# A change to a kernel

A Trainium2 kernel in raw Bass. Each change is traced through the code before it is run; then its result is given, and at the end why.

## The inputs

The reference program's inputs, by name, type and shape:

~~~text
x: float32 [6250, 256]
src: int32 [106250]
dst: int32 [106250]
edge_attr_16: float32 [106250, 16]
edge_attr_4: float32 [106250, 4]
edge_attr_64: float32 [106250, 64]
L0_gnn_W_up0: float32 [64, 64]
L0_gnn_W_up1: float32 [64, 64]
L0_gnn_M1: float32 [16, 64]
L0_gnn_M2: float32 [64, 64]
L0_gnn_M3: float32 [64, 64]
L0_gnn_M4: float32 [64, 256]
L0_gnn_W_lin0: float32 [64, 64]
L0_gnn_W_lin1: float32 [64, 64]
L0_gnn_Wsc0: float32 [64, 64]
L0_gnn_Wsc1: float32 [64, 64]
L0_gnn_Wc0: float32 [64, 5]
L0_gnn_Wc1: float32 [64, 4]
L0_gnn_WB0: float32 [64, 64]
L0_gnn_WB1: float32 [64, 64]
L0_gnn_gamma0: float32 [64]
L0_gnn_beta0: float32 [64]
L0_gnn_gamma1: float32 [64]
L1_gnn_W_src: float32 [256, 256]
L1_gnn_gamma: float32 [256]
L1_gnn_beta: float32 [256]
L2_gnn_W: float32 [256, 256]
L2_gnn_W_e: float32 [64, 256]
L2_gnn_att_src: float32 [8, 32]
L2_gnn_att_dst: float32 [8, 32]
L2_gnn_att_edge: float32 [8, 32]
L2_gnn_bias: float32 [256]
L2_gnn_gamma: float32 [256]
L2_gnn_beta: float32 [256]
L3_gnn_W: float32 [256, 256]
L3_gnn_att_src: float32 [8, 32]
L3_gnn_att_dst: float32 [8, 32]
L3_gnn_bias: float32 [256]
L3_gnn_gamma: float32 [256]
L3_gnn_beta: float32 [256]
~~~

## The kernel

This version passes the check below. Parts that the changes do not touch are left out, as marked.

~~~python
from contextlib import ExitStack
import numpy as np
import concourse.bass as bass
from concourse import mybir
F32 = mybir.dt.float32
BF16 = mybir.dt.bfloat16
I32 = mybir.dt.int32
ALU = mybir.AluOpType
ACT = mybir.ActivationFunctionType
AX = mybir.AxisListType
DVE = mybir.EngineType.DVE
PE = mybir.EngineType.PE
ds = bass.ds
P = 128
N, E, D = 6250, 106250, 256
NT = 49
# ... lines 17 to 21 left out
ST = ET + NT
Z = 7
SP_ = Z * P
C = 64
H, CH = 8, 32
HW = CH + 1
TW = H * HW
G = 7
# ... lines 30 to 34 left out
U = 16
NB = ST // U
U2 = 10
NB2 = ST // U2
UC = 8
NBC = ST // UC
EU = 10
LW = 4 * P + 1
HD = 2 * H * (U + 1) + P + 1
class Count:
    def __init__(self, sem):
        self.sem, self.base, self.n = sem, 0, 0
    def inc(self, ins, by=1):
        ins.then_inc(self.sem, by)
        self.n += by
        return ins
    def value(self):
        return self.base + self.n
# ... lines 53 to 55 left out
    es = ExitStack()
# ... lines 57 to 106 left out
def reach(eng, sem, value):
    if not isinstance(value, int) or value > 0:
        eng.wait_ge(sem, value)
class Net:
    pass
def tiles(ap):
    return ap.rearrange("(t p) f -> p t f", p=P)
def wide(t):
    return t.rearrange("p a d -> p (a d)")
def prepare(nc, k):
    names = ["ld", "pd", "fill", "pool", "lf", "cnt", "c", "tile", "step", "gx", "gs", "f", "tr", "ev", "mt", "me", "ms",
             "ml", "nx", "pn", "sc", "sl", "st", "hd", "v", "ct", "cv", "e0", "e1", "w0", "w1", "d"]
    es, s = scope(nc, ["prep_" + n for n in names],
                  [("prep_" + n, k.gathered.pop()) for n in ("gd", "gr", "g0", "g1")])
    with es:
        S = {n: s["prep_" + n] for n in names + ["gd", "gr", "g0", "g1"]}
        def sb(name, shape, dt=F32):
            return es.enter_context(nc.sbuf_tensor("prep_" + name, shape, dt))
# ... lines 125 to 173 left out
        block = es.enter_context(nc.Block())
# ... lines 175 to 224 left out
        def _(g):
# ... lines 226 to 245 left out
            for m in range(Z):
                at = bass.IndirectOffsetOnAxis(ap=ti[:, m:m + 1], axis=0)
                g.indirect_dma_start(dsti[:, m, :], None, k.dst_tab, at).then_inc(S["gd"], 16)
            for m in range(Z):
                at = bass.IndirectOffsetOnAxis(ap=ti[:, m:m + 1], axis=0)
                g.indirect_dma_start(srci[:, m, :], None, k.src_tab, at).then_inc(S["gr"], 16)
            g.wait_ge(S["d"], 16 * 6)
            for m in range(Z):
                b = m % 2
                at = bass.IndirectOffsetOnAxis(ap=ti[:, m:m + 1], axis=0)
# ... lines 256 to 260 left out
        def _(a):
            for m in range(Z):
                b = m % 2
                a.wait_ge(S[f"g{b}"], 32 * (m // 2 + 1))
                a.dma_start(k.rbf_steps[m * P:(m + 1) * P, :], extra[b][:, :]).then_inc(S[f"e{b}"], 16)
                a.dma_start(k.sh_steps[m * P:(m + 1) * P, :], extrs[b][:, :]).then_inc(S[f"e{b}"], 16)
            a.wait_ge(S["e0"], 32 * 4)
            a.wait_ge(S["e1"], 32 * 3)
        @block.tensor
        def _(pe):
# ... lines 271 to 283 left out
            nc.tensor.transpose(ps[1][0:4 * Z, 0:P], meta[:, :, :].rearrange("p a m -> p (a m)"), k.ident[:, :]
                                ).then_inc(S["tr"], 1)
            pe.wait_ge(S["mt"], 2)
            nc.tensor.transpose(ps[6][0:2 * Z, 0:P], meta2[:, :, :].rearrange("p a m -> p (a m)"), k.ident[:, :]
                                ).then_inc(S["tr"], 1)
            pe.wait_ge(S["ct"], 2)
            nc.tensor.transpose(ps[7][0:1, 0:NB], ct[:, :], k.ident[0:NB, 0:NB]).then_inc(S["tr"], 1)
            nc.tensor.transpose(ps[7][:, 64:64 + NB], usew[:, :], k.ident[0:NB, 0:NB]).then_inc(S["tr"], 1)
        @block.vector
        def _(v):
            c = Count(S["v"])
            def step(ins):
                c.inc(ins)
                v.wait_ge(c.sem, c.value())
# ... lines 298 to 309 left out
            nc.vector.tensor_reduce(cnt[:, :], cmp[:, :, :], AX.X, ALU.add).then_inc(S["cnt"], 1)
# ... lines 311 to 349 left out
            v.wait_ge(S["tr"], 1)
            c.inc(nc.vector.tensor_copy(k.src_of[:, 0:4 * P], ps[2][:, 0:4 * P]))
            c.inc(nc.vector.tensor_copy(k.src_of[:, 4 * P:Z * P], ps[3][:, 0:3 * P]))
            v.wait_ge(S["tr"], 2)
            c.inc(nc.vector.tensor_copy(k.dst_in[:, 0:4 * P], ps[4][:, 0:4 * P]))
            c.inc(nc.vector.tensor_copy(k.dst_in[:, 4 * P:Z * P], ps[5][:, 0:3 * P]))
            v.wait_ge(S["tr"], 3)
# ... lines 357 to 375 left out
            v.wait_ge(S["tr"], 4)
            nc.vector.tensor_copy(metaT2[:, :], ps[6][0:2 * Z, 0:P]).then_inc(S["me"], 1)
            K = U + 1
# ... lines 379 to 393 left out
            v.wait_ge(S["tr"], 6)
# ... lines 395 to 399 left out
def row_stats(nc, k, tag):
    es, s = scope(nc, [tag + n for n in ("st", "ag", "ep", "sq", "rc")])
    with es:
# ... lines 403 to 405 left out
        block = es.enter_context(nc.Block())
        @block.vector
        def _(v):
# ... lines 409 to 415 left out
            v.wait_ge(s[tag + "sq"], 1)
# ... lines 417 to 422 left out
        def _(a):
            a.wait_ge(s[tag + "ep"], 1)
            nc.scalar.activation(std[:, :], k.rstd[:, :], ACT.Sqrt).then_inc(s[tag + "sq"], 1)
def project(nc, k, tag, load_weights, weight_loads, outputs, width, split=False, att=None, self_score=False):
    names = ["w", "h", "tr", "ht", "mm", "o", "sum", "fold", "st0", "st1", "kp", "sc"]
    es, s = scope(nc, [tag + n for n in names])
    with es:
        S = {n: s[tag + n] for n in names}
        def sb(name, shape, dt=F32):
            return es.enter_context(nc.sbuf_tensor(tag + name, shape, dt))
# ... lines 433 to 443 left out
        psT = es.enter_context(nc.psum_tensor(tag + "psT", [P, 2, 512], F32))
        psO = es.enter_context(nc.psum_tensor(tag + "psO", [P, 2, 512], F32))
        block = es.enter_context(nc.Block())
# ... lines 447 to 449 left out
            def _(g):
                g.memset(w[:, :, :], 0.0).then_inc(S["fold"], 1)
# ... lines 452 to 467 left out
        def _(a):
# ... lines 469 to 479 left out
            def evacuate(t, b):
# ... lines 481 to 484 left out
                if split:
# ... lines 486 to 488 left out
                    nc.scalar.activation(ov[:, 1], pv[:, 1], ACT.Copy).then_inc(S["o"], 1)
                else:
                    nc.scalar.activation(o[:, b, :], psO[:, b, 0:ow], ACT.Copy).then_inc(S["o"], 1)
# ... lines 492 to 497 left out
        def _(pe):
# ... lines 499 to 501 left out
            def turn(t, b):
                pe.wait_ge(S["h"], t + 1)
                reach(pe, S["ht"], t - 1)
                for q in range(2):
                    ins = nc.tensor.transpose(psT[:, b, q * P:(q + 1) * P], h[:, b, q * P:(q + 1) * P], k.ident[:, :])
                ins.then_inc(S["tr"], 1)
            def multiply(t, b):
                pe.wait_ge(S["ht"], t + 1)
                reach(pe, S["o"], t - 1)
                for q in range(2):
                    if split:
                        ins = nc.tensor.matmul(psO[:, b, q * D:(q + 1) * D], hT[:, b, q, :], w[:, q, :],
                                               start=True, stop=True)
                    else:
                        ins = nc.tensor.matmul(psO[:, b, 0:ow], hT[:, b, q, :], w[:, q, :],
                                               start=(q == 0), stop=(q == 1))
                ins.then_inc(S["mm"], 1)
# ... lines 519 to 524 left out
        def _(v):
            if att:
# ... lines 527 to 536 left out
                for q in range(2):
                    def total(out, a):
                        nc.vector.tensor_reduce(out, prod[:, q, a, :].rearrange("p (h c) -> p h c", c=CH),
                                                AX.X, ALU.add).then_inc(S["fold"], 1)
# ... lines 541 to 543 left out
            def copy(t, b):
                v.wait_ge(S["tr"], t + 1)
                reach(v, S["mm"], t - 1)
                nc.vector.tensor_copy(hT[:, b, :, :].rearrange("p q c -> p (q c)"),
                                      psT[:, b, 0:2 * P]).then_inc(S["ht"], 1)
# ... lines 549 to 556 left out
            if att:
                c = Count(S["sc"])
                def step(ins):
                    c.inc(ins)
                    v.wait_ge(c.sem, c.value())
# ... lines 562 to 572 left out
def aggregate(nc, k, tag, w_e, att_edge):
    names = ["idx0", "idx1", "idx2", "idx3", "sel", "off", "mm", "acc", "cl", "go", "deg", "w", "wz", "v", "lf0", "lf1", "lf2", "lf3", "ft", "fe", "em",
             "ev", "es0", "es1", "es2", "es3"]
    es, s = scope(nc, [tag + n for n in names], [(tag + n, k.gathered.pop()) for n in ("gat0", "gat1", "gat2", "gat3")])
    with es:
        S = {n: s[tag + n] for n in names + ["gat0", "gat1", "gat2", "gat3"]}
        def sb(name, shape, dt=F32):
            return es.enter_context(nc.sbuf_tensor(tag + name, shape, dt))
        W = D + 1
        idx = [sb(f"idx{b}", [P, U2], I32) for b in range(4)]
        rows = [sb(f"rows{b}", [P, U2, W]) for b in range(4)]
# ... lines 584 to 594 left out
        block = es.enter_context(nc.Block())
        f_sem, e_sem = [S[f"lf{b}"] for b in range(4)], [S[f"es{b}"] for b in range(4)]
        parts = ((0, 3), (3, EU // 2))
# ... lines 598 to 608 left out
        def _(sp):
# ... lines 610 to 612 left out
            def load(t, b, i, left):
                if later(i):
                    sp.wait_ge(r_sem[b], i * per)
                sp.dma_start(idx[b][:, :], k.src_of[:, ds(t * U2, U2)]).then_inc(i_sem[b], 16)
                if left and later(i):
                    sp.wait_ge(S["ft"], t - 3)
                if left == EU:
                    sp.dma_start(f[b][:, :, :], tiles(k.attr[ds(t * (EU * P), EU * P), :])).then_inc(f_sem[b], 16)
                elif left:
                    sp.dma_start(f[b][0:LE, 0, :], k.attr[FT * P:E, :]).then_inc(f_sem[b], 16)
            eras(sp, load)
        @block.gpsimd
        def _(g):
            def gather(t, b, i):
                g.wait_ge(i_sem[b], i * 16 + 16)
                if later(i):
                    g.wait_ge(S["mm"], (t - 3) * U2)
                g.sem_inc(S["go"], 1)
                for u in range(U2):
                    g.indirect_dma_start(rows[b][:, u, 0:D], None, k.table,
                                         bass.IndirectOffsetOnAxis(ap=idx[b][:, u:u + 1], axis=0)
                                         ).then_inc(r_sem[b], 16)
            fours(g, NB2, gather)
        @block.tensor
        def _(pe):
            def turn(t, b, i):
                pe.wait_ge(f_sem[b], i * 16 + 16)
                reach(pe, S["fe"], t)
                for n in range(EU // 2):
                    m = 0 if n < 3 else 1
                    ins = nc.tensor.transpose(psF[:, m, (n - 3 * m) * P:(n - 3 * m + 1) * P],
                                              f[b][:, 2 * n:2 * n + 2, :].rearrange("p u f -> p (u f)"), k.ident[:, :])
                ins.then_inc(S["ft"], 1)
# ... lines 646 to 652 left out
            def multiply(t, b, i, left):
                if left:
                    turn(t, b, i)
                pe.wait_ge(S["sel"], t + 1)
                pe.wait_ge(r_sem[b], i * per + per)
                for u in range(U2):
                    if later(i) or b * U2 + u >= 4:
                        pe.wait_ge(S["acc"], t * U2 + (u - 3))
                    nc.tensor.matmul(psA[:, (b * U2 + u) % 4, 0:W], sel[b % 2][:, u, :], rows[b][:, u, :], start=True,
                                     stop=True).then_inc(S["mm"], 1)
                if left:
                    attribute(t, b, i)
# ... lines 665 to 668 left out
        def _(a):
            def leave(t, b, i, left):
# ... lines 671 to 674 left out
                for m, (n0, n1) in enumerate(parts):
                    ins = nc.scalar.activation(fT[:, b, n0:n1, :].rearrange("p n e -> p (n e)"),
                                               psF[:, m, 0:(n1 - n0) * P], ACT.Copy)
# ... lines 678 to 681 left out
                for m, (n0, n1) in enumerate(parts):
                    ins = nc.scalar.activation(res[:, b, n0:n1, :].rearrange("p n e -> p (n e)"),
                                               psS[:, m, 0:(n1 - n0) * P], ACT.Copy)
                ins.then_inc(S["ev"], 1)
                a.wait_ge(S["ev"], t + 1)
                n = EU if left == EU else 2
                a.dma_start(k.edge_tab[ds(t * EU, n), :].rearrange("(n r) (h e) -> (r h) n e", r=2, h=H),
                            res[:, b, 0:n // 2, :]).then_inc(e_sem[b], 16)
            def one_hot(t, b, i):
                reach(a, S["mm"], (t - 1) * U2)
                for u in range(U2):
                    ins = nc.scalar.activation(sel[b % 2][:, u, :], k.iota[:, :], ACT.Abs, bias=k.dst_in[:, ds(t * U2 + u, 1)],
                                               scale=-1.0)
                ins.then_inc(S["off"], 1)
                a.wait_ge(S["off"], t + 1)
# ... lines 697 to 704 stand in the diff
        @block.vector
        def _(v):
            for b in range(4):
                nc.vector.memset(rows[b][:, :, D:], 1.0).then_inc(S["cl"], 1)
            nc.vector.memset(k.acc[:, :, :], 0.0).then_inc(S["cl"], 1)
            nc.vector.memset(V[:, :], 0.0).then_inc(S["wz"], 1)
            v.wait_ge(S["w"], 48)
            nc.vector.tensor_tensor(we[:, :], we[:, :], av[:, :], ALU.mult).then_inc(S["wz"], 1)
            v.wait_ge(S["wz"], 2)
            nc.vector.tensor_reduce(fold[:, :], we[:, :].rearrange("p (h c) -> p h c", c=CH), AX.X, ALU.add
# ... lines 715 to 719 left out
            def add(t, b, i):
                _, at = nc.values_load_multi_w_load_instructions(
                    k.node_tile[0:1, ds(t * U2, U2)], engines=[DVE], min_val=0, max_val=NT - 1,
                    skip_runtime_bounds_check_because="made in prepare() from counts of at most NT - 1")
                for u in range(U2):
                    v.wait_ge(S["mm"], t * U2 + (u + 1))
                    if u == 0 and isinstance(t, int) and t == 0:
                        v.wait_ge(S["cl"], 5)
                    else:
                        v.wait_ge(S["acc"], t * U2 + u)
                    to = wide(k.acc[:, ds(at[u], 1), :])
                    nc.vector.tensor_tensor(to, to, psA[:, (b * U2 + u) % 4, 0:W], ALU.add).then_inc(S["acc"], 1)
            pairs(v, NB2, add)
            v.wait_ge(S["acc"], ST)
            nc.vector.tensor_copy(k.deg[:, :], k.acc[:, :, D]).then_inc(S["deg"], 1)
            v.wait_ge(S["deg"], 1)
def convolve(nc, k, tag):
    names = ["idx0", "idx1", "lr0", "lr1", "ls0", "ls1", "w", "wf", "sel", "sk", "msg", "mm", "acc",
             "rt", "rx", "m1", "a1", "m2", "a2", "m3", "a3", "tp", "cl", "go"]
    es, s = scope(nc, [tag + n for n in names], [(tag + "gat0", k.gathered.pop()), (tag + "gat1", k.gathered.pop())])
    QB = UC // 2
    EC = QB * P
    with es:
        S = {n: s[tag + n] for n in names + ["gat0", "gat1"]}
        def sb(name, shape, dt=F32):
            return es.enter_context(nc.sbuf_tensor(tag + name, shape, dt))
        def pt(name, shape):
            return es.enter_context(nc.psum_tensor(tag + name, shape, F32))
# ... lines 748 to 750 left out
        rows = [sb(f"rows{b}", [P, UC, D]) for b in range(2)]
# ... lines 752 to 763 left out
        psT = pt("psT", [P, 2, 2, 512])
        psA = pt("psA", [P, 2, 2, D])
        block = es.enter_context(nc.Block())
# ... lines 767 to 782 left out
        def _(sp):
# ... lines 784 to 790 left out
            def load(t, b, i):
                if later(i):
                    sp.wait_ge(g_sem[b], i * (16 * UC))
                sp.dma_start(idx[b][:, :], k.src_of[:, ds(t * UC, UC)]).then_inc(i_sem[b], 16)
                if later(i):
                    sp.wait_ge(S["sk"], (t - 1) * QB)
                sp.dma_start(sh[b][:, :, :], k.sh_steps[ds(t * UC, UC), :].rearrange("t (e f) -> e t f", f=4)
                             ).then_inc(ls_sem[b], 16)
# ... lines 799 to 814 left out
        def _(a):
            def stage(q, t, b):
                n, free = (("rt", "m1"), ("m1", "m2"), ("m2", "m3"), ("m3", None))[q]
                a.wait_ge(S[n], t + 1)
                if free is not None:
                    reach(a, S[free], t - 1)
                else:
                    reach(a, S["tp"], (t - 1) * QB)
                to = (rT, r1, r2, r3)[q][b]
                nc.scalar.activation(to[:, :], psM[0:32, b, :] if q == 0 else psM[:, b, :],
                                     ACT.Copy if q == 0 else ACT.Silu).then_inc(S[("rx", "a1", "a2", "a3")[q]], 1)
# ... lines 826 to 862 left out
        def _(pe):
            pe.wait_ge(S["w"], 16 * 8)
            pe.wait_ge(S["wf"], 4)
            def turn(t, b, i):
                pe.wait_ge(lr_sem[b], i * 16 + 16)
                reach(pe, S["a3"], t - 1)
                for n in range(QB):
                    ins = nc.tensor.transpose(psM[0:32, b, n * P:(n + 1) * P],
                                              rbf[b][:, 2 * n:2 * n + 2, :].rearrange("p u f -> p (u f)"),
                                              k.ident[:, :])
                ins.then_inc(S["rt"], 1)
# ... lines 874 to 877 left out
            def last_layer(t, b, q):
# ... lines 879 to 881 left out
                for u in range(2):
                    half = slice(u * C, u * C + C)
# ... lines 884 to 886 left out
            def multiply(t, b, q):
# ... lines 888 to 900 left out
            turn(0, 0, 0)
            turn(1, 1, 0)
# ... lines 903 to 907 left out
            turn(2, 0, 1)
            last_layer(0, 0, 0)
            last_layer(0, 0, 1)
            def body(t, b, i):
                for q in range(QB):
                    if q == 1 and is_one(t + 1):
                        layer(3, t + 1, 1 - b)
                    if q == 1 and is_one(t + 2):
                        layer(1, t + 2, b)
                    if q == 3 and is_one(t + 2):
# ... lines 918 to 928 stand in the diff
            nc.vector.memset(k.acc[:, :, 0:D], 0.0).then_inc(S["cl"], 1)
            v.wait_ge(S["w"], 16 * 8)
            inv3 = float(1.0 / np.sqrt(np.float32(3.0)))
            nc.vector.tensor_scalar(m4[:, 3 * C:], m4[:, 3 * C:], inv3, None, ALU.mult).then_inc(S["wf"], 1)
            def select(t, b, i):
                reach(v, S["sk"], (t - 1) * QB)
                nc.vector.tensor_tensor(sel[b][:, :, :], k.iota[:, :].unsqueeze(1).broadcast_to([P, UC, P]),
                                        k.dst_in[:, ds(t * UC, UC)].unsqueeze(2).broadcast_to([P, UC, P]),
                                        ALU.is_equal).then_inc(S["sel"], 1)
            def products(t, b, i, q):
# ... lines 939 to 942 left out
                x = rows[b][:, 2 * q:2 * q + 2, :].rearrange("p u (k c) -> p u k c", c=C)
                tp = psT[:, q % 2, :, 0:D].rearrange("p u (k c) -> p u k c", c=C)
                nc.vector.tensor_tensor(prod[:, q % 2, :, 0:8:7, :], tp[:, :, 0:2, :],
                                        x[:, :, 0:1, :].broadcast_to([P, 2, 2, C]), ALU.mult)
                for u in range(2):
                    ins = nc.vector.tensor_tensor(
                        prod[:, q % 2, u, 1:7, :].rearrange("p (k x) c -> p k x c", k=2),
                        tp[:, u, 2:4, :].unsqueeze(2).broadcast_to([P, 2, 3, C]),
                        x[:, u, 1:4, :].unsqueeze(1).broadcast_to([P, 2, 3, C]), ALU.mult)
                ins.then_inc(S["msg"], 1)
            def tiles_of(at, n):
                return nc.values_load_multi_w_load_instructions(
                    k.node_tile[0:1, ds(at, n)], engines=[DVE], min_val=0, max_val=NT - 1,
                    skip_runtime_bounds_check_because="made in prepare() from counts of at most NT - 1")[1]
            def add(t, q, at):
                v.wait_ge(S["mm"], t * UC + (2 * q + 2))
                for u in range(2):
                    if isinstance(t, int) and t * UC + 2 * q + u == 0:
                        v.wait_ge(S["cl"], 1)
                    else:
                        v.wait_ge(S["acc"], t * UC + (2 * q + u))
                    to = wide(k.acc[:, ds(at[u], 1), 0:D])
                    nc.vector.tensor_tensor(to, to, psA[:, q % 2, u, :], ALU.add).then_inc(S["acc"], 1)
            select(0, 0, 0)
            products(0, 0, 0, 0)
            def body(t, b, i):
                first = isinstance(t, int) and t == 0
                at = [None, None, *tiles_of(0, UC - 2)] if first else tiles_of(t * UC - 2, UC)
                for q in range(QB):
                    if q == 2 and is_one(t + 1):
                        select(t + 1, 1 - b, i + b)
                    if q < QB - 1:
                        products(t, b, i, q + 1)
                    elif is_one(t + 1):
                        products(t + 1, 1 - b, i + b, 0)
                    if q:
                        add(t, q - 1, at[2 * q:2 * q + 2])
                    elif not first:
                        add(t - 1, QB - 1, at[0:2])
            batches(v, body)
# ... lines 983 to 1119 stand in the diff
    with es:
        S = {n: s[tag + n] for n in names}
        def sb(name, shape):
            return es.enter_context(nc.sbuf_tensor(tag + name, shape, F32))
        gamma = sb("gamma", [P, D])
        beta = sb("beta", [P, D])
        mean = sb("mean", [P, D])
        scale = sb("scale", [P, D])
        std = sb("std", [P, D])
        h = sb("h", [P, 2, G, D])
        sq = sb("sq", [P, 2, G, D])
        tt = sb("tt", [P, 2, G, D])
        rdeg = sb("rdeg", [P, NT])
        ps = es.enter_context(nc.psum_tensor(tag + "ps", [P, 2, 512], F32))
        block = es.enter_context(nc.Block())
        def group(t):
            return k.acc[:, t * G:(t + 1) * G, 0:D]
        def row(t):
            return k.acc[:, t, 0:D]
        def each(vector):
            return vector.unsqueeze(1).broadcast_to([P, G, vector.shape[1]])
        @block.sync
        def _(sp):
            for dst, parts in ((gamma, gammas), (beta, betas)):
                for off, a in parts:
                    sp.dma_start(dst[:, off:off + a.shape[0]], a.partition_broadcast(P)).then_inc(S["row"], 16)
        @block.scalar
        def _(a):
# ... lines 1148 to 1157 left out
            def square(t, b, i):
                a.wait_ge(S["d"], t + 1)
                reach(a, S["sum2"], t - 1)
                nc.scalar.activation(sq[:, b], group(t), ACT.Square).then_inc(S["sq"], 1)
# ... lines 1162 to 1166 left out
        def _(pe):
# ... lines 1168 to 1178 left out
            def total2(t, b, i, more):
                pe.wait_ge(S["sq"], t + 1)
# ... lines 1181 to 1189 left out
        def _(v):
# ... lines 1191 to 1219 left out
            if vectors:
                three = ps[:, 1, C:D].rearrange("p (x c) -> p c x", x=3)
                nc.vector.tensor_reduce(std[:, 0:C], three, AX.X, ALU.add).then_inc(S["r"], 1)
# ... lines 1223 to 1258 left out
def gat(nc, k, tag, edge, own):
# ... lines 1260 to 1262 left out
    es, s = scope(nc, [tag + n for n in names], [(tag + f"ga{b}", k.gathered.pop()) for b in range(3)])
    with es:
        S = {n: s[tag + n] for n in names + ["ga0", "ga1", "ga2"]}
        RW = TW + (H if own else 0)
        K = U + 1
        HU = H * U
        def sb(name, shape, dt=F32):
            return es.enter_context(nc.sbuf_tensor(tag + name, shape, dt))
        def pt(name, shape):
            return es.enter_context(nc.psum_tensor(tag + name, shape, F32))
        idx = [sb(f"idx{b}", [P, U], I32) for b in range(3)]
        rows = [sb(f"rows{b}", [P, U, RW]) for b in range(3)]
# ... lines 1275 to 1291 left out
        of = sb("of", [1, H, K])
        ob = sb("ob", [1, H, K])
        inc = sb("inc", [1, 2, HU])
# ... lines 1295 to 1301 left out
        psT = pt("psT", [HU, 512])
        psC = pt("psC", [P, 512])
        psA = pt("psA", [P, 4, 512])
        block = es.enter_context(nc.Block())
# ... lines 1306 to 1310 left out
        def _(sp):
            def load(t, b, i):
# ... lines 1313 to 1325 left out
                if later(i):
                    sp.wait_ge(S["A"], t - 2)
# ... lines 1328 to 1330 left out
        def _(g):
            def gather(t, b, i):
                g.wait_ge(ix[b], i * 16 + 16)
                for u in range(U):
                    if later(i) and u % 4 == 0:
                        g.wait_ge(S["mm"], t * U + (u + 4 - 3 * U))
                        g.sem_inc(S["go"], 1)
                    g.indirect_dma_start(rows[b][:, u, 0:TW], None, k.sender_rows,
                                         bass.IndirectOffsetOnAxis(ap=idx[b][:, u:u + 1], axis=0)
                                         ).then_inc(gas[b], 16)
            triples(g, NB, gather)
        @block.tensor
        def _(pe):
            def spread(t, b, i):
                _, at = nc.values_load_multi_w_load_instructions(
# ... lines 1346 to 1353 left out
            def sums(t, b, steps):
                for u in steps:
                    if u % (U // 2) == 0:
                        half = u // (U // 2)
                        pe.wait_ge(S["msg"], t * 2 + (half + 1))
                        pe.wait_ge(S["sel"], t * 2 + (half + 1))
# ... lines 1360 to 1362 left out
            def turn(t):
                pe.wait_ge(S["z"], t + 1)
                reach(pe, S["msg"], t * 2)
                nc.tensor.transpose(psT[:, 0:P], z[:, :, :].rearrange("p h u -> p (h u)"), k.ident[:, :]
                                    ).then_inc(S["zt"], 1)
            def edges_of(t):
# ... lines 1369 to 1371 left out
                nc.tensor.transpose(psC[0:1, HU:2 * HU], loc[:, 0:1], k.ident[:, :]).then_inc(S["tb"], 1)
            def columns(t, b, i):
                pe.wait_ge(S["cp"], t + 1)
# ... lines 1375 to 1378 left out
            def factors(t, b, i):
# ... lines 1380 to 1382 left out
                at = hd[b][0:1, 2 * H * K:2 * H * K + P]
                nc.tensor.matmul(psC[:, 3 * P:3 * P + H], at, al[0:1, :], start=True, stop=False)
                nc.tensor.matmul(psC[:, 3 * P:3 * P + H], at, minus[0:1, :], start=False, stop=True).then_inc(S["A"], 1)
            def back(t):
# ... lines 1387 to 1389 left out
                nc.tensor.transpose(psT[:, P:2 * P], df[:, :], k.ident[:, :]).then_inc(S["dt"], 1)
# ... lines 1391 to 1413 left out
        def _(a):
            def one_hot(t, half):
                u0 = half * (U // 2)
                reach(a, S["mm"], t * U + (u0 + U // 2 - U))
                for u in range(u0, u0 + U // 2):
                    ins = nc.scalar.activation(sel[:, u, :], k.iota[:, :], ACT.Abs, bias=k.dst_in[:, ds(t * U + u, 1)],
                                               scale=-1.0)
                ins.then_inc(S["c"], 1)
                a.wait_ge(S["c"], t * 2 + (half + 1))
                part = sel[:, u0:u0 + U // 2, :]
                nc.scalar.activation(part, part, ACT.Relu, bias=k.ones[:, 0:1], scale=-1.0).then_inc(S["sel"], 1)
            def body(t, b, i):
# ... lines 1426 to 1430 left out
                nc.scalar.activation(tb[0:1, :, 0:U], psC[0:1, HU:2 * HU].rearrange("o (h u) -> o h u", h=H), ACT.Copy
                                     ).then_inc(S["tr"], 1)
# ... lines 1433 to 1435 left out
                nc.scalar.activation(inc[0:1, 1, :].rearrange("o (h u) -> o h u", h=H), ob[0:1, :, 1:K], ACT.Copy
                                     ).then_inc(S["cp"], 1)
# ... lines 1438 to 1442 left out
                nc.scalar.activation(cin[:, :], psC[0:HU, 2 * HU:2 * HU + 2], ACT.Copy).then_inc(S["cs"], 1)
# ... lines 1444 to 1455 left out
        def _(v):
            for t_, c_ in ((tb, LOW), (of, LOW), (minus, -1.0), (tf, LOW), (ob, LOW)):
                nc.vector.memset(t_[:, :] if t_ is minus else t_[:, :, :], c_).then_inc(S["init"], 1)
            nc.vector.memset(k.acc[:, :, :], 0.0).then_inc(S["init"], 1)
# ... lines 1460 to 1476 left out
            def within(t, b, i):
# ... lines 1478 to 1485 left out
                else:
                    nc.vector.tensor_scalar(zz[:, :], psT[:, 0:P], useless, None, ALU.add).then_inc(S["v"], 1)
# ... lines 1488 to 1496 left out
            def between(t, b, i):
                nc.vector.tensor_copy(tf[0:1, :, 0], of[0:1, :, U]).then_inc(S["v"], 1)
                v.wait_ge(hds[b], i * 16 + 16)
                v.wait_ge(S["tr"], t + 1)
# ... lines 1501 to 1544 left out
                    nc.vector.tensor_tensor(to, to, psA[:, u % 4, 0:RW], ALU.add).then_inc(S["acc"], 1)
# ... lines 1546 to 1555 left out
            def body(t, b, i):
# ... lines 1557 to 1559 left out
                else:
                    at = tiles_of(t - 1)
# ... lines 1562 to 1583 left out
def attend(nc, k, tag, bias, gamma, beta, own, out=None):
    names = ["row", "ld0", "ld1", "h", "hb", "d", "ex", "t", "y", "sa", "ag", "ep", "sq", "sh", "n", "u", "x", "s0", "s1", "ag2", "gm"]
    es, s = scope(nc, [tag + n for n in names])
    with es:
        S = {n: s[tag + n] for n in names}
        def sb(name, shape):
            return es.enter_context(nc.sbuf_tensor(tag + name, shape, F32))
# ... lines 1591 to 1609 left out
        block = es.enter_context(nc.Block())
        sums = k.acc[:, :, 0:TW].rearrange("p n (h c) -> p n h c", c=HW)
# ... lines 1612 to 1675 left out
        def _(v):
# ... lines 1677 to 1679 left out
                def step(ins):
                    c.inc(ins)
                    v.wait_ge(c.sem, c.value())
# ... lines 1683 to 1724 left out
            def finish(t, b):
                v.wait_ge(S["n"], t + 1)
                nc.vector.tensor_tensor(y[:, b], y[:, b], each(gamma_row), ALU.mult).then_inc(S["gm"], 1)
                if own:
                    nc.vector.tensor_tensor(k.x[:, group(t), :], k.x[:, group(t), :], each(beta_row), ALU.add
                                            ).then_inc(S["u"], 1)
                v.wait_ge(S["gm"], t + 1)
                v.wait_ge(S["u"], t + 1)
                nc.vector.tensor_tensor(k.x[:, group(t), :], k.x[:, group(t), :], y[:, b], ALU.add).then_inc(S["x"], 1)
# ... lines 1734 to 1742 left out
    es, s = scope(nc, [tag + n for n in ("s0", "s1")], [(tag + f"g{b}", k.gathered.pop()) for b in range(2)])
    with es:
        row = [es.enter_context(nc.sbuf_tensor(f"{tag}row{b}", [P, H * P], F32)) for b in range(2)]
        block = es.enter_context(nc.Block())
        @block.gpsimd
        def _(g):
            for m in range(Z):
                b = m % 2
                reach(g, s[f"{tag}s{b}"], 16 * (m // 2))
                g.indirect_dma_start(row[b][:, :], None, k.edge_tab, bass.IndirectOffsetOnAxis(ap=k.tile_of[:, m:m + 1],
                                                                                               axis=0)
                                     ).then_inc(s[f"{tag}g{b}"], 16)
        @block.sync
        def _(sp):
            for m in range(Z):
                b = m % 2
                sp.wait_ge(s[f"{tag}g{b}"], 16 * (m // 2 + 1))
                sp.dma_start(k.edge_steps[m * P:(m + 1) * P, :], row[b][:, :]).then_inc(s[f"{tag}s{b}"], 16)
            sp.wait_ge(s[f"{tag}s0"], 16 * 4)
            sp.wait_ge(s[f"{tag}s1"], 16 * 3)
def build(nc, ins, out):
# ... lines 1764 to 1768 left out
    def dram(name, shape, dt=F32):
# ... lines 1770 to 1783 left out
    k.skip = dram("skip", [NP, D])
    k.sender_rows = dram("sender_rows", [NP, TW])
    with ExitStack() as es:
        def sb(name, shape, dt=F32):
            return es.enter_context(nc.sbuf_tensor(name, shape, dt))
# ... lines 1789 to 1796 left out
        k.ident = sb("ident", [P, P])
# ... lines 1798 to 1814 left out
        with nc.sbuf_tensor("acc0", [P, NT, D], F32) as k.acc:
# ... lines 1816 to 1823 left out
        def by_heads(name):
            def load(sp, w, sem):
                for q in range(2):
                    sp.dma_start(w[:, q, 0:TW].rearrange("p (h c) -> p h c", c=HW)[:, :, 0:CH],
                                 ins[name][q * P:(q + 1) * P, :].rearrange("p (h c) -> p h c", c=CH)).then_inc(sem, 16)
            return load
        project(nc, k, "p1", plain, 2, [(k.table, 0, D)], D)
        with nc.sbuf_tensor("acc1", [P, NT, D + 1], F32) as k.acc:
# ... lines 1832 to 1834 left out
        for layer in (2, 3):
# ... lines 1836 to 1840 left out
            with nc.sbuf_tensor(f"acc{layer}", [P, NT, TW + (H if last else 0)], F32) as k.acc:
# ... lines 1842 to 1855 left out
~~~

## The check

Each version is built for the chip and then run in the instruction-level simulator with its race detector on. The run must end, and the outputs must be finite and agree with the reference within bounds. A version can fail by a data race, a semaphore race, a deadlock, NaN or inf, wrong values, a read of memory that it has not written, or a refusal by the build. The simulator fills memory that was never written with NaN and refuses most reads of bytes that still belong to an earlier tile. The race detector takes semaphore waits and drains, with what follows from them, as order. Queue order serves between TensorE's matmuls and transposes, except in the row-tile case below; on another engine it does not order a compute instruction's write after an earlier compute instruction's read, whatever the distance. It also counts as data races, when nothing orders them, two engines on one PSUM bank and 32-partition quadrant, reads included; two matmuls from different row tiles of one tiling mode into one bank and quadrant; and two Pool instructions in which different Q7 cores both read or both write the same 16 partitions, the cores being counted from each operand's start partition. A wait on an engine's compute instruction covers its earlier compute instructions. Most reads of SBUF or PSUM bytes last written under another tensor's name are refused, padding included.

## Change 1, to the kernel above

~~~diff
--- before.py
+++ after.py
@@ -697,8 +697,10 @@
                 nc.scalar.activation(sel[b % 2][:, :, :], sel[b % 2][:, :, :], ACT.Relu, bias=k.ones[:, 0:1], scale=-1.0
                                      ).then_inc(S["sel"], 1)
             def body(t, b, i, left):
-                one_hot(t, b, i)
+                if not (isinstance(t, int) and t == NB2 - 1):
+                    one_hot(t + 1, (b + 1) % 4, i)
                 leave(t, b, i, left)
+            one_hot(0, 0, 0)
             eras(a, body)
             for b in range(4):
                 a.wait_ge(e_sem[b], 16 * 21)
@@ -918,11 +920,11 @@
                         layer(2, t + 2, b)
                     if q == 3 and is_one(t + 3):
                         turn(t + 3, 1 - b, i + (b + 3) // 2)
-                    multiply(t, b, q)
                     if q < QB - 2:
                         last_layer(t, b, q + 2)
                     elif is_one(t + 1):
                         last_layer(t + 1, 1 - b, q + 2 - QB)
+                    multiply(t, b, q)
             batches(pe, body)
         @block.vector
         def _(v):
@@ -983,137 +985,167 @@
             add(NBC - 1, QB - 1, tiles_of(ST - 2, 2))
             v.wait_ge(S["acc"], ST)
 def contract(nc, k, tag):
-    names = ["w", "wz", "cp", "skip0", "skip1", "tr", "at", "lin", "a", "sq", "v", "c", "b0", "b1", "out", "o"]
+    names = ["w", "skip0", "skip1", "tr", "at", "lin", "a", "sq", "c", "b", "out", "o"]
     es, s = scope(nc, [tag + n for n in names])
     with es:
         S = {n: s[tag + n] for n in names}
         def sb(name, shape):
             return es.enter_context(nc.sbuf_tensor(tag + name, shape, F32))
-        skip = [sb(f"skip{b}", [P, D]) for b in range(2)]
-        wl = sb("wl", [128, 4, C])
-        wb = sb("wb", [C, 2, C])
-        c0 = sb("c0", [C, 5])
-        c1 = sb("c1", [C, 4])
-        sums = sb("sums", [P, 2, D])
-        aT = sb("aT", [128, 2, 2, P])
-        A = sb("A", [C, 2, 4, P])
-        sq = sb("sq", [C, 2, 3, P])
-        vv = sb("vv", [C, 2, P])
-        q0 = sb("q0", [C, P])
-        q1 = sb("q1", [C, P])
-        B = sb("B", [C, 2, 4, P])
-        psT = es.enter_context(nc.psum_tensor(tag + "psT", [128, 2, 512], F32))
-        psL = es.enter_context(nc.psum_tensor(tag + "psL", [C, 2, 512], F32))
-        psO = es.enter_context(nc.psum_tensor(tag + "psO", [P, 2, 512], F32))
+        def pt(name, shape):
+            return es.enter_context(nc.psum_tensor(tag + name, shape, F32))
+        NQ = (NT + 7) // 8
+        skip = [sb(f"skip{b}", [P, 8, D]) for b in range(2)]
+        wl = sb("wl", [P, 2, C])
+        wb = sb("wb", [P, 2, C])
+        c0 = sb("c0", [P, 5])
+        c1 = sb("c1", [P, 4])
+        aT = [sb(f"aT{h}", [P, 2, 512]) for h in range(2)]
+        A = sb("A", [P, 2, 4, 512])
+        sq = sb("sq", [P, 2, 3, 512])
+        vv = sb("vv", [P, 512])
+        q0 = sb("q0", [P, 512])
+        q1 = sb("q1", [P, 512])
+        B = sb("B", [P, 2, 4, 512])
+        psT = pt("psT", [P, 2, 512])
+        psL = pt("psL", [P, 4, 512])
+        psO = pt("psO", [P, 2, 512])
         block = es.enter_context(nc.Block())
         skips = [S["skip0"], S["skip1"]]
-        @block.gpsimd
-        def _(g):
-            g.memset(wl[:, :, :], 0.0).then_inc(S["wz"], 1)
-            def stage(t, b, i):
-                reach(g, S["tr"], t - 1)
-                g.tensor_copy(sums[:, b, :], k.acc[:, t, 0:D]
-                              ).then_inc(S["cp"], 1)
-            for t in range(NT):
-                stage(t, t % 2, t // 2)
+        sides = (slice(0, C), slice(C, P))
+        def four(g, h):
+            return range(8 * g + 4 * h, min(8 * g + 4 * h + 4, NT))
+        def halves(g):
+            return [h for h in range(2) if four(g, h)]
+        def parts(g):
+            return range((len(four(g, 0)) + 1) // 2)
+        def shape(g):
+            return slice(0, C * len(halves(g))), slice(0, P * len(four(g, 0)))
         @block.sync
         def _(sp):
-            sp.wait_ge(S["wz"], 1)
-            for n in range(4):
-                half = slice(n % 2 * C, n % 2 * C + C)
-                sp.dma_start(wl[half, n, :], k.w["W_lin1" if n else "W_lin0"]).then_inc(S["w"], 16)
-            for n in range(2):
-                sp.dma_start(wb[:, n, :], k.w[f"WB{n}"]).then_inc(S["w"], 16)
-            sp.dma_start(c0[:, :], k.w["Wc0"]).then_inc(S["w"], 16)
-            sp.dma_start(c1[:, :], k.w["Wc1"]).then_inc(S["w"], 16)
-            def load(t, b, i):
-                reach(sp, S["o"], t - 1)
-                sp.dma_start(skip[b][:, :], k.skip[t * P:(t + 1) * P, :]).then_inc(skips[b], 16)
-            for t in range(NT):
-                load(t, t % 2, t // 2)
+            for h in range(2):
+                for q in range(2):
+                    sp.dma_start(wl[sides[h], q, :], k.w["W_lin1" if h or q else "W_lin0"]).then_inc(S["w"], 16)
+                    sp.dma_start(wb[sides[h], q, :], k.w[f"WB{q}"]).then_inc(S["w"], 16)
+                sp.dma_start(c0[sides[h], :], k.w["Wc0"]).then_inc(S["w"], 16)
+                sp.dma_start(c1[sides[h], :], k.w["Wc1"]).then_inc(S["w"], 16)
+            for g in range(NQ):
+                reach(sp, S["o"], 2 * (g - 1))
+                n = min(8, NT - 8 * g)
+                sp.dma_start(skip[g % 2][:, 0:n, :], tiles(k.skip[8 * g * P:(8 * g + n) * P, :])
+                             ).then_inc(skips[g % 2], 16)
         @block.tensor
         def _(pe):
-            pe.wait_ge(S["w"], 16 * 8)
-            def maps(t, b, i):
-                reach(pe, S["at"], t - 1)
-                pe.wait_ge(S["cp"], t + 1)
-                for q in range(2):
-                    ins = nc.tensor.transpose(psT[:, b, q * P:(q + 1) * P], sums[:, b, q * 128:(q + 1) * 128],
-                                              k.ident[0:P, 0:P])
+            pe.wait_ge(S["w"], 16 * 12)
+            def turn(g, h):
+                reach(pe, S["at"], 2 * g + h)
+                for j, t in enumerate(four(g, h)):
+                    for q in range(2):
+                        ins = nc.tensor.transpose(psT[:, q, j * P:(j + 1) * P], k.acc[:, t, q * P:(q + 1) * P],
+                                                  k.ident[:, :])
                 ins.then_inc(S["tr"], 1)
-                pe.wait_ge(S["at"], t + 1)
-                reach(pe, S["sq"], t - 1)
+            def maps(g, h):
+                pe.wait_ge(S["at"], 2 * g + h + 1)
+                reach(pe, S["a"], g)
+                reach(pe, S["sq"], g)
+                cols = shape(g)[1]
                 for n in range(4):
-                    ins = nc.tensor.matmul(psL[:, b, n * P:(n + 1) * P], wl[:, n, :], aT[:, b, n // 2, :],
-                                           start=True, stop=True)
+                    ins = nc.tensor.matmul(psL[sides[h], n, cols], wl[sides[n % 2], n // 2, :],
+                                           aT[h][sides[n % 2], n // 2, cols], start=True, stop=True)
                 ins.then_inc(S["lin"], 1)
-            def out(t, b, i):
-                pe.wait_ge(S["b1"], t + 1)
-                reach(pe, S["o"], t - 1)
-                for n in range(4):
-                    ins = nc.tensor.matmul(psO[:, b, n * C:(n + 1) * C], B[:, b, n, :], wb[:, min(n, 1), :],
-                                           start=True, stop=True)
+            def out(g, jj):
+                pe.wait_ge(S["b"], g + 1)
+                reach(pe, S["o"], 2 * g + jj)
+                for j in (2 * jj, 2 * jj + 1):
+                    for n in range(4):
+                        for h in halves(g):
+                            if j < len(four(g, h)):
+                                ins = nc.tensor.matmul(psO[:, h, j % 2 * D + n * C:j % 2 * D + (n + 1) * C],
+                                                       B[sides[h], g % 2, n, j * P:(j + 1) * P],
+                                                       wb[sides[h], min(n, 1), :], start=True, stop=True)
                 ins.then_inc(S["out"], 1)
-            for t in range(NT + 1):
-                if t < NT:
-                    maps(t, t % 2, t // 2)
-                if t >= 1:
-                    out(t - 1, (t - 1) % 2, (t - 1) // 2)
+            for g in range(NQ + 1):
+                if g < NQ:
+                    for h in halves(g):
+                        turn(g, h)
+                    for h in halves(g):
+                        maps(g, h)
+                if g >= 1:
+                    for jj in parts(g - 1):
+                        out(g - 1, jj)
         @block.scalar
         def _(a):
-            def leave(t, b, i):
-                a.wait_ge(S["tr"], t + 1)
-                reach(a, S["lin"], t - 1)
-                nc.scalar.activation(aT[:, b, :, :].rearrange("p q c -> p (q c)"), psT[:, b, 0:2 * P],
-                                     ACT.Copy).then_inc(S["at"], 1)
-                a.wait_ge(S["lin"], t + 1)
-                reach(a, S["b1"], t - 1)
-                nc.scalar.activation(A[:, b, :, :].rearrange("p n e -> p (n e)"), psL[:, b, 0:4 * P],
-                                     ACT.Copy).then_inc(S["a"], 1)
-                nc.scalar.activation(sq[:, b, :, :].rearrange("p n e -> p (n e)"), psL[:, b, P:4 * P],
-                                     ACT.Square).then_inc(S["sq"], 1)
-            for t in range(NT):
-                leave(t, t % 2, t // 2)
+            def leave(g, h):
+                a.wait_ge(S["tr"], 2 * g + h + 1)
+                reach(a, S["lin"], 2 * (g - 1) + h + 1)
+                cols = shape(g)[1]
+                for q in range(2):
+                    ins = nc.scalar.activation(aT[h][:, q, cols], psT[:, q, cols], ACT.Copy)
+                ins.then_inc(S["at"], 1)
+            def mapped(g):
+                a.wait_ge(S["lin"], 2 * g + len(halves(g)))
+                reach(a, S["b"], g - 1)
+                rows, cols = shape(g)
+                for n in range(1, 4):
+                    ins = nc.scalar.activation(sq[rows, g % 2, n - 1, cols], psL[rows, n, cols], ACT.Square)
+                ins.then_inc(S["sq"], 1)
+                for n in range(4):
+                    ins = nc.scalar.activation(A[rows, g % 2, n, cols], psL[rows, n, cols], ACT.Copy)
+                ins.then_inc(S["a"], 1)
+            for g in range(NQ):
+                for h in halves(g):
+                    leave(g, h)
+                mapped(g)
         @block.vector
         def _(v):
-            v.wait_ge(S["w"], 16 * 8)
+            v.wait_ge(S["w"], 16 * 12)
             chain = Count(S["c"])
             def step(ins):
                 chain.inc(ins)
                 v.wait_ge(chain.sem, chain.value())
-            def polynomials(t, b, i):
-                a0, a1, w = A[:, b, 0, :], A[:, b, 1:4, :], vv[:, b, :]
-                v.wait_ge(S["sq"], t + 1)
-                v.wait_ge(S["a"], t + 1)
-                step(nc.vector.tensor_reduce(w, sq[:, b].rearrange("p x e -> p e x"), AX.X, ALU.add))
-                reach(v, S["out"], t - 1)
-                def mul_add(out, in_, m, plus):
-                    return nc.vector.tensor_scalar(out, in_, m, plus, ALU.mult, ALU.add)
-                def stt(out, in0, scalar, in1, op0, op1):
-                    return nc.vector.scalar_tensor_tensor(out=out, in0=in0, scalar=scalar, in1=in1, op0=op0, op1=op1)
-                chain.inc(mul_add(q0[:, :], a0, c0[:, 3:4], c0[:, 1:2]))
-                step(mul_add(q1[:, :], a0, c1[:, 2:3], c1[:, 1:2]))
-                chain.inc(nc.vector.tensor_tensor(q0[:, :], q0[:, :], a0, ALU.mult))
-                step(nc.vector.tensor_tensor(q1[:, :], q1[:, :], a0, ALU.mult))
-                chain.inc(stt(q0[:, :], w, c0[:, 4:5], q0[:, :], ALU.mult, ALU.add))
-                step(stt(q1[:, :], w, c1[:, 3:4], q1[:, :], ALU.mult, ALU.add))
-                step(stt(q0[:, :], q0[:, :], c0[:, 0:1], a0, ALU.add, ALU.mult))
-                chain.inc(stt(B[:, b, 0, :], w, c0[:, 2:3], q0[:, :], ALU.mult, ALU.add))
-                stt(B[:, b, 1:4, :], q1[:, :].unsqueeze(1).broadcast_to([C, 3, P]), c1[:, 0:1], a1,
-                    ALU.add, ALU.mult).then_inc(S["b1"], 1)
-                v.wait_ge(S["b1"], t + 1)
-                v.wait_ge(chain.sem, chain.value())
-            def finish(t, b, i):
-                v.wait_ge(S["out"], t + 1)
-                v.wait_ge(skips[b], i * 16 + 16)
-                nc.vector.tensor_tensor(k.acc[:, t, 0:D], psO[:, b, 0:D],
-                                        skip[b][:, :], ALU.add).then_inc(S["o"], 1)
-            for t in range(NT + 1):
-                if t < NT:
-                    polynomials(t, t % 2, t // 2)
-                if t >= 1:
-                    finish(t - 1, (t - 1) % 2, (t - 1) // 2)
-            v.wait_ge(S["o"], NT)
+            def stt(out, in0, scalar, in1, op0, op1):
+                return nc.vector.scalar_tensor_tensor(out=out, in0=in0, scalar=scalar, in1=in1, op0=op0, op1=op1)
+            def polynomials(g):
+                rows, cols = shape(g)
+                b = g % 2
+                a0, w, p0, p1 = A[rows, b, 0, cols], vv[rows, cols], q0[rows, cols], q1[rows, cols]
+                def of(c, n):
+                    return c[rows, n:n + 1]
+                v.wait_ge(S["sq"], g + 1)
+                step(nc.vector.tensor_tensor(w, sq[rows, b, 0, cols], sq[rows, b, 1, cols], ALU.add))
+                chain.inc(nc.vector.tensor_tensor(w, w, sq[rows, b, 2, cols], ALU.add))
+                if g >= 1:
+                    finish(g - 1, 0)
+                v.wait_ge(S["a"], g + 1)
+                reach(v, S["out"], 2 * (g - 1))
+                chain.inc(nc.vector.tensor_scalar(p0, a0, of(c0, 3), of(c0, 1), ALU.mult, ALU.add))
+                step(nc.vector.tensor_scalar(p1, a0, of(c1, 2), of(c1, 1), ALU.mult, ALU.add))
+                chain.inc(nc.vector.tensor_tensor(p0, p0, a0, ALU.mult))
+                step(nc.vector.tensor_tensor(p1, p1, a0, ALU.mult))
+                chain.inc(stt(p0, w, of(c0, 4), p0, ALU.mult, ALU.add))
+                step(stt(p1, w, of(c1, 3), p1, ALU.mult, ALU.add))
+                chain.inc(stt(p0, p0, of(c0, 0), a0, ALU.add, ALU.mult))
+                step(stt(B[rows, b, 1:4, cols], p1.unsqueeze(1).broadcast_to([p1.shape[0], 3, p1.shape[1]]), of(c1, 0),
+                         A[rows, b, 1:4, cols], ALU.add, ALU.mult))
+                stt(B[rows, b, 0, cols], w, of(c0, 2), p0, ALU.mult, ALU.add).then_inc(S["b"], 1)
+                v.wait_ge(S["b"], g + 1)
+            def finish(g, jj):
+                v.wait_ge(S["out"], 2 * g + jj + 1)
+                v.wait_ge(skips[g % 2], 16 * (g // 2 + 1))
+                for h in halves(g):
+                    n = min(2, len(four(g, h)) - 2 * jj)
+                    j = 4 * h + 2 * jj
+                    ins = nc.vector.tensor_tensor(k.acc[:, 8 * g + j:8 * g + j + n, 0:D],
+                                                  psO[:, h, 0:n * D].rearrange("p (t d) -> p t d", d=D),
+                                                  skip[g % 2][:, j:j + n, :], ALU.add)
+                ins.then_inc(S["o"], 1)
+            for g in range(NQ + 1):
+                if g < NQ:
+                    polynomials(g)
+                if g >= 1:
+                    for jj in parts(g - 1):
+                        if jj >= 1 or g == NQ:
+                            finish(g - 1, jj)
+            v.wait_ge(S["o"], 2 * (NQ - 1) + 1)
 def batch_norm(nc, k, tag, gammas, betas, vectors):
     names = ["row", "deg", "h", "y", "sum", "m", "d", "sq", "sum2", "r", "sd", "t", "u", "x"]
     es, s = scope(nc, [tag + n for n in names])
~~~

### Trace

1. Diff, hunk by hunk.
 - `aggregate`, ACT: `one_hot(t + 1, ...)` is issued before `leave(t)`, and `one_hot(0, 0, 0)` before the loop. Touches `sel[0..1]` and semaphores `mm`, `off`, `sel`.
 - `convolve`, PE: `multiply(t, b, q)` moves behind `last_layer`. Touches `psT`, `psA` and semaphores `msg`, `tp`, `mm`.
 - `contract`: rewritten from 49 single tiles to groups of 8. The Pool copy, `sums`, `wz` and `cp` go. `psL` goes from 2 banks to 4, beside `psT` (2) and `psO` (2), most SBUF tiles are wider, and `b0`/`b1` become `b`.

2. Hunk 1: can `sel` be overwritten while PE reads it? `one_hot(t+1)` now waits `reach(a, S["mm"], t * U2)`, meaning batches 0..t-1 are multiplied. It writes `sel[(b+1)%4 % 2]`, last read by batch t-1. At t=0 batch 1 writes the untouched `sel[1]`; at t=40 the wait is 400, and batch 39 ends at 400. `off` waits are t+2 for batch t+1, matching one increment per call in order. No overlap remains.

3. Does hunk 1 form a cycle? ACT order is `one_hot(0), one_hot(1), leave(0), one_hot(2), leave(1)`. `one_hot(t+1)` needs the matmuls of batch t-1. Those need `turn(t-1)` with `fe` at t-1, set by `leave(t-2)`, and `sel` at t, set by `one_hot(t-1)`. Both are earlier on ACT. `leave(t)` then needs `turn(t)`, which follows batch t-1 on PE. Every edge points backward, so there is no cycle.

4. Last trip: `not (isinstance(t, int) and t == NB2 - 1)` needs a static last t, otherwise the columns read would be past the last batch. The body of `eras` is left out. The 84 edge batches (`16 * 21` on four semaphores) leave a tail with another `left`, which is compatible with a static end, but that is not shown. No fault can be based on it.

5. Hunk 2: does moving `multiply` form a cycle? At PE trip q, `last_layer(q+2)` reuses `psT[q%2]`, which needs `products(q)`. DVE issues that at its trip q-1, before `add(q-2)`. It needs `tp` from `last_layer(q)` and the prod slot of `multiply(q-2)`, both from PE trip q-2. `multiply(q)` then needs `add(q-2)`, which needs `multiply(q-2)`. `last_layer(t+1, ., 0)` at q=2 needs `a3`, fed by `layer(3, t+1)` at q=1, and ACT waits `tp` only to t*QB. Nothing waits forward.

6. Does `last_layer` have its own wait on `msg`, or did it lean on the wait in `multiply`? Lines 879-881 are left out, as is the head of `multiply`. The order between `products(q)` reading `psT` and this rewrite is therefore not visible. It remains the unseen risk of this hunk, not a finding.

7. Contract sizes. NQ = 56//8 = 7. Groups 0..5 have two halves of four tiles. In group 6, `four(6,0)` is {48} and `four(6,1)` is empty, giving rows 0:64, cols 0:128 and one part. PSUM is 2+4+2 = 8 banks, exactly the memory. The SBUF tiles come to about 75 KiB: skip 16, aT 8, A 16, sq 12, B 16, the rest about 7. With acc0 at 49 KiB that is 124 KiB; the remaining residents are not all printed, so no total can be formed.

8. Weights: 2 × (4 + 2) = 12 DMAs, and both waits read `16 * 12`. `wl[sides[0],0]` is W_lin0 and the other three are W_lin1. Map n uses `wl[sides[n%2], n//2]` with `aT[h][sides[n%2], n//2]`, which is feature n*64+c after the transpose. That is the old mapping without the zeros, so dropping the memset loses nothing. `c0` and `c1` are filled on both halves.

9. Row tiles: does any bank get two? In `maps`, bank n of `psL` takes row tile `sides[n%2]` only; h selects partitions 0:64 or 64:128, different column tiles and quadrants. In `out`, bank h of `psO` takes row tile `sides[h]` only. The transposes use the full array on `psT`. The Trainium skill's page on PSUM warns of different row tiles in one bank and quadrant; this layout never produces that. Operands start at partition 0 or 64 on both sides, outputs are at most 512 fp32 in one bank, and no group accumulates over `start=True`.

10. `psT` and `aT`: `turn(g,h)` waits `at >= 2g+h`, the previous copy; `leave` waits `tr` at 2g+h+1 and `lin` at 2(g-1)+h+1, the last reader of `aT[h]`. At g=6, `turn` needs 12 and six groups gave 12. PE and ACT alternate on these banks.

11. `psL`, `A`, `sq`: `mapped(g)` waits `lin` at 2g+2 (13 for g=6, whose total is 13). `maps(g)` waits `a` and `sq` at g, after both ACT reads of g-1. `mapped(g)` waits `b >= g-1`, the end of `polynomials(g-2)` on the same slot. The increment sits on its last instruction, which covers the earlier reads.

12. DVE chain: is `w` read too soon? The second add into `w` is only `chain.inc`, but the later `step` on p1 waits the full count before any `stt` reads `w`. Each p0 update is followed by a p1 step that covers it. `B[.., 1:4, ..]` is stepped before `B[.., 0, ..]` reads p0. `q0` and `vv` are reused after `v.wait_ge(S["b"], g + 1)`. The formulas equal the old ones; the sum of three squares is now two adds. All operands start in quadrant 0.

13. `psO`, `B`, `o`: `out(g,jj)` waits `o >= 2g+jj`. `finish(g-1,0)` runs inside `polynomials(g)` and `finish(g-1,1)` after it, so `o` rises in order 2(g-1)+1, 2g. Before rewriting `B[b]`, DVE waits `out >= 2(g-1)`, the end of `out(g-2)`.
 Cycle test at g=3: `finish(2,0)` needs `out(2,0)`, on PE after `maps(3)`. That needs `b>=3` and `o>=4`; `finish(1,1)` ended trip 2 with 4. `out(2,1)` needs `o>=5`, which `finish(2,0)` provides. `sq` at 4 depends on `maps(3)`, already ahead on PE.
 End: `out(6,0)` needs b 7 and o 12; `finish(6,0)` gives 13, and the final wait is 2*6+1 = 13.

14. Skip: load g waits `o >= 2(g-1)`, both finishes of g-2, and the reader waits 16*(g//2+1), so only one load per semaphore is in flight. For g=6, n=1 and rows 6144..6271 exist. `finish` writes `k.acc` tiles whose transposes precede `out` on PE, and the `out` wait covers them. The Pool copy's waits left together with its only consumer; `turn` reads `k.acc` directly, and its earlier writer in `convolve` ends with the wait on `acc` at ST.

15. Forecast: no printed line fails. The riskiest new access is the pair of row tiles in `psL` and `psO`, closed by giving each bank one row tile (`wl[sides[n % 2], ...]` into bank n, `B[sides[h], ...]` into bank h). Residual doubt lies in the unseen waits of `last_layer`, the end of `eras`, and the SBUF total. A pass is expected.

Verdict before the run: it passes the check (chance of passing: 77 in 100).

### Result

The version passed the check. It also gave the right result on a Trainium2 chip.

## Why change 1 passed

A near version deadlocked:

~~~text
DeadlockException: Deadlock detected!
simulate(): machine quiescent with 58 timeline(s) still parked — deadlock:
  core 0 I-3980: parked on SemWait { wait: SyncWait { sync_type: semaphore, id: 202, ant_name: Some("t0o"), wait_mode: sem_ge_imm, wait_value: Some(2), wait_reg: None }, receive_overhead_ns: 0 }
  core 0 I-4056: parked on SemWait { wait: SyncWait { sync_type: semaphore, id: 202, ant_name: Some("t0o"), wait_mode: sem_ge_imm, wait_value: Some(1), wait_reg: None }, receive_overhead_ns: 29 }
[cut]
~~~

From that version to this one:

~~~diff
--- before.py
+++ after.py
@@ -1017,4 +1017,6 @@
         def halves(g):
             return [h for h in range(2) if four(g, h)]
+        def parts(g):
+            return range((len(four(g, 0)) + 1) // 2)
         def shape(g):
             return slice(0, C * len(halves(g))), slice(0, P * len(four(g, 0)))
@@ -1063,12 +1065,12 @@
                 ins.then_inc(S["out"], 1)
             for g in range(NQ + 1):
-                for h in range(2):
-                    if g < NQ and h in halves(g):
-                        turn(g, h)
-                    if g >= 1 and 2 * h < len(four(g - 1, 0)):
-                        out(g - 1, h)
                 if g < NQ:
                     for h in halves(g):
+                        turn(g, h)
+                    for h in halves(g):
                         maps(g, h)
+                if g >= 1:
+                    for jj in parts(g - 1):
+                        out(g - 1, jj)
         @block.scalar
         def _(a):
@@ -1112,4 +1114,6 @@
                 step(nc.vector.tensor_tensor(w, sq[rows, b, 0, cols], sq[rows, b, 1, cols], ALU.add))
                 chain.inc(nc.vector.tensor_tensor(w, w, sq[rows, b, 2, cols], ALU.add))
+                if g >= 1:
+                    finish(g - 1, 0)
                 v.wait_ge(S["a"], g + 1)
                 reach(v, S["out"], 2 * (g - 1))
@@ -1139,6 +1143,6 @@
                     polynomials(g)
                 if g >= 1:
-                    for jj in range(2):
-                        if 2 * jj < len(four(g - 1, 0)):
+                    for jj in parts(g - 1):
+                        if jj >= 1 or g == NQ:
                             finish(g - 1, jj)
             v.wait_ge(S["o"], 2 * (NQ - 1) + 1)
~~~

The easiest place to break is the loop through `psO`. `out(g, 1)` waits `reach(pe, S["o"], 2 * g + jj)`, so it needs `finish(g, 0)` on DVE. In DVE order that follows the `S["sq"]` wait of `polynomials(g + 1)`, which `maps(g + 1)` on PE must feed.

The passing PE loop issues both `turn(g, h)` and both `maps(g, h)` before any `out(g - 1, jj)`. `maps(g)` waits only on `at`, `a` and `sq`, so `sq` reaches g+1 without `out(g - 1, 1)`.

The near version put `out(g - 1, h)` beside `turn(g, h)`, ahead of `maps(g, h)`. At g=1 `out(0, 1)` waits for `o` at 1. `finish(0, 0)` stood after `polynomials(1)`, which waits for `sq` at 2; that needs `maps(1)`, queued behind `out(0, 1)`. The message fits: `t0o` at 1 is likely `out(0, 1)`, and at 2 likely the sync load of g=2 (`2 * (g - 1)`). The other parked waits are cut.

Moving `finish(g - 1, 0)` into `polynomials` alone would not have cured it (not run): it still stands behind `v.wait_ge(S["sq"], g + 1)`. The deciding rule, in-order waits on each engine, comes from the code and the message.

The trace in hindsight. The forecast was right. Step 13 decided it: for g=3 it places `maps(3)` ahead of `out(2,0)`, and has `finish(2,0)` raise `o` to 5 for `out(2,1)`. Recounted, `o` is 4 after `finish(1,1)` and 13 at the end, as stated. Steps 3, 4, 5 and 6 partly rest on left-out lines: where `fe` rises, how `eras` ends, and the waits in `last_layer` and `multiply`. Step 7 could form no full SBUF total. The pass settles these doubts as far as the check goes: the build found space, and the unseen waits sufficed. The chip run also gave the right result.

To carry over. When work is software-pipelined over PE and DVE through one PSUM buffer, follow each buffer-free wait to the instruction that raises it, and check that nothing ahead of that instruction on its engine needs work queued behind the waiter.
